# A change to a kernel

A Trainium2 kernel in raw Bass. Each change is traced through the code before it is run; then its result is given, and at the end why.

## The inputs

From the reference program:

~~~python
kernel_name = 'mk_gnn_resnorm_d1_gnn_r8_0f5931'
_drawn_inputs = setup_inputs
def setup_inputs(seed: int=0):
    np.random.seed(seed)
    _w = jnp.asarray
    def _rec_inputs():
        import jax
        import jax.numpy as jnp
        _gk = jax.random.key(seed)
        x = -0.0003713 + 1 * jax.random.normal(jax.random.fold_in(_gk, 1), (6250, 256), jnp.float32)
        src = jax.random.randint(jax.random.fold_in(_gk, 2), (200000,), 0, 6250, jnp.int32)
        dst = jnp.minimum((6250 * jax.random.uniform(jax.random.fold_in(_gk, 3), (200000,)) ** 2.0).astype(jnp.int32), 49999)
        _o = jnp.argsort(dst, stable=True)
        src = src[_o]
        dst = dst[_o]
        return (x, src, dst)
    x, src, dst = _rec_inputs()
    def _L0_gnn_setup():
        import jax, jax.numpy as jnp
        import numpy as np
        N = 6250
        E = 100000
        D_IN = 256
        D_H = 512
        D_OUT = 256
        key = jax.random.key(seed)
        ks = jax.random.split(key, 12)
        s = lambda d: 1.0 / np.sqrt(d)
        x = jax.random.normal(ks[0], (N, D_IN), dtype=jnp.float32)
        edge_index = jax.random.randint(ks[1], (2, E), 0, N, dtype=jnp.int64)
        W_rel = jax.random.uniform(ks[2], (D_IN, D_H), jnp.float32, -s(D_IN), s(D_IN))
        b_rel = jax.random.uniform(ks[3], (D_H,), jnp.float32, -s(D_IN), s(D_IN))
        W_root = jax.random.uniform(ks[4], (D_IN, D_H), jnp.float32, -s(D_IN), s(D_IN))
        W_ih = jax.random.uniform(ks[5], (4 * D_H, D_H), jnp.float32, -s(D_H), s(D_H))
        W_hh = jax.random.uniform(ks[6], (4 * D_H, D_H), jnp.float32, -s(D_H), s(D_H))
        b_ih = jax.random.uniform(ks[7], (4 * D_H,), jnp.float32, -s(D_H), s(D_H))
        b_hh = jax.random.uniform(ks[8], (4 * D_H,), jnp.float32, -s(D_H), s(D_H))
        W_fc = jax.random.uniform(ks[9], (D_H, D_OUT), jnp.float32, -s(D_H), s(D_H))
        b_fc = jax.random.uniform(ks[10], (D_OUT,), jnp.float32, -s(D_H), s(D_H))
        return {'x': x, 'edge_index': edge_index, 'W_rel': W_rel, 'b_rel': b_rel, 'W_root': W_root, 'W_ih': W_ih, 'W_hh': W_hh, 'b_ih': b_ih, 'b_hh': b_hh, 'W_fc': W_fc, 'b_fc': b_fc}
    _L0_gnn_all = _L0_gnn_setup()
    _L0_gnn_in = {k: v for k, v in _L0_gnn_all.items() if k in ('W_rel', 'b_rel', 'W_root', 'W_ih', 'W_hh', 'b_ih', 'b_hh', 'W_fc', 'b_fc')}
    del _L0_gnn_all
    return {'x': x, 'src': src, 'dst': dst, 'L0_gnn_W_rel': _L0_gnn_in['W_rel'], 'L0_gnn_b_rel': _L0_gnn_in['b_rel'], 'L0_gnn_W_root': _L0_gnn_in['W_root'], 'L0_gnn_W_ih': _L0_gnn_in['W_ih'], 'L0_gnn_W_hh': _L0_gnn_in['W_hh'], 'L0_gnn_b_ih': _L0_gnn_in['b_ih'], 'L0_gnn_b_hh': _L0_gnn_in['b_hh'], 'L0_gnn_W_fc': _L0_gnn_in['W_fc'], 'L0_gnn_b_fc': _L0_gnn_in['b_fc']}
def setup_inputs(seed=0):
    import zlib
    import numpy as np
    out = dict(_drawn_inputs(seed))
    spreads = {}
    factors = {'L0_gnn_b_rel': 36.09, 'L0_gnn_b_ih': 8.0, 'L0_gnn_b_hh': 8.0}
    for name, (base, spread) in spreads.items():
        noise = np.random.default_rng([zlib.crc32(name.encode()), seed]).standard_normal(out[name].shape)
        drawn = base * np.exp(spread * noise) if base else spread * noise
        out[name] = jnp.asarray(drawn.astype(out[name].dtype))
    for name, factor in factors.items():
        out[name] = (out[name] * factor).astype(out[name].dtype)
    return out
~~~

## The kernel

This version passes the check below. Parts that the changes do not touch are left out, as marked.

~~~python
from contextlib import ExitStack
import concourse.bass as bass
from concourse import mybir
N_NODES, N_EDGES = 6250, 200000
D_IN, D_H, D_OUT = 256, 512, 256
P = 128
# ... lines 7 to 19 stand in the diff
X_BATCHES = SRC_HI // X_BATCH
# ... lines 21 to 32 stand in the diff
HIGH_BITS = -4096
XR = 5
X_PIECES = N_NODES // TN // XR
KI, KH = D_IN // P, D_H // P
# ... lines 37 to 40 left out
T_MORE, T_STEPS, T_GROUP0, W_LO, W_N = 0, 64, 65, 128, 256
T_COLS = 384
def gnn_kernel(nc, x, xT, xb, srcT, dstT, dstq, w_rel, w_root, w_ihT, w_fc, b_rel, b_ih, b_hh, b_fc, out):
    f32, f32r, i32, bf16, f16 = mybir.dt.float32, mybir.dt.float32r, mybir.dt.int32, mybir.dt.bfloat16, mybir.dt.float16
    ALU, ACT, AX = mybir.AluOpType, mybir.ActivationFunctionType, mybir.AxisListType
    ds = bass.ds
    x_parts = nc.dram_tensor("x_parts", (N_NODES, D_ROW), f32, kind="Internal").ap()
    with ExitStack() as ctx:
        def sb(name, shape, dt=f32):
            return ctx.enter_context(nc.sbuf_tensor(name, shape, dt))
        def pb(name, shape, dt=f32):
            return ctx.enter_context(nc.psum_tensor(name, shape, dt))
# ... lines 53 to 63 stand in the diff
        zero_bf = sb("zero_bf", [P, 512], bf16)
        src_sb = sb("src_sb", [P, CHUNK_COLS], i32)
        dst_f = sb("dst_f", [P, CHUNK_COLS])
        src_lo = sb("src_lo", [P, CHUNK_COLS], f16)
        key = sb("key", [P, CHUNK_COLS])
        chunk_stat = sb("chunk_stat", [QP, 2, QPC + 1])
# ... lines 70 to 87 stand in the diff
        mv = sb("mv", [TN, 2, 2])
        ve = sb("ve", [TN, 2])
        std = sb("std", [TN, 2])
        r0 = sb("r0", [TN, 2])
        nt = sb("nt", [TN, 2])
        rstd = sb("rstd", [TN, 2])
        wrel_sb = sb("wrel_sb", [P, KI, D_H])
        wroot_sb = sb("wroot_sb", [P, KI, D_H])
# ... lines 96 to 101 left out
        bfc_sb = sb("bfc_sb", [TN, D_OUT])
        rows_f = rows[:, :, :].bitcast(f32)
# ... lines 104 to 107 left out
        x_in = [flat[0:TN, x_at + i * XR * D_IN:x_at + (i + 1) * XR * D_IN].rearrange("p (r d) -> p r d", r=XR) for i in range(3)]
        x_at += 3 * XR * D_IN
        x_out = [flat[0:TN, x_at + i * XR * D_ROW:x_at + (i + 1) * XR * D_ROW].rearrange("p (r h d) -> p r h d", r=XR, h=2) for i in range(2)]
        x_pieces = x.rearrange("(p r) d -> p r d", p=TN)
        x_parts_pieces = x_parts.rearrange("(p r) (h d) -> p r h d", p=TN, h=2)
        flat_a = adj[:, :, :].rearrange("p k n -> p (k n)")
        below = flat_a[0:QP, 0:WINDOWS * QPC]
        counts = flat_a[0:QP, 7400:7400 + 2 * TILES + 2 * WINDOWS + 1]
# ... lines 116 to 121 stand in the diff
        ps_win = pb("ps_win", [P, 512])
        ps_blk = [pb(f"ps_blk{b}", [P, 512]) for b in range(BANKS)]
        ps_tr = pb("ps_tr", [P, 512])
# ... lines 125 to 132 left out
        const_made = sem("const_made")
        setup = sem("setup")
        counts_ready = sem("counts_ready")
        counted = sem("counted")
        table_ready = sem("table_ready")
        gate_bias_ready = sem("gate_bias_ready")
        idx_copied = sem("idx_copied")
# ... lines 140 to 149 stand in the diff
        xs_used = sem("xs_used")
        agg_done = sem("agg_done")
        low_copied = sem("low_copied")
        agg_evac = sem("agg_evac")
        tr_done = sem("tr_done")
# ... lines 155 to 174 left out
        def _(sp):
# ... lines 176 to 181 left out
            sp.sem_inc(gathered, RING)
# ... lines 183 to 194 left out
            steps = sp.value_load(table[0:1, T_STEPS:T_STEPS + 1], min_val=2, max_val=MAX_STEPS)
            with sp.Fori(0, (steps + (RING - 1)) // RING) as r:
                for k in range(RING):
                    for j in range(QC):
                        sp.wait_ge(landed[k][j], r * 16 + 16)
                    sp.sem_inc(gathered, 1)
        @block.gpsimd
        def _(pool):
            g = nc.gpsimd
            imprecise = dict(allow_small_or_imprecise_dtypes=True)
            for nodes, base in ((tile_first, FIRST_TILE * TN), (tile_end, (FIRST_TILE + 1) * TN)):
                g.iota(nodes[:, :], pattern=[[TN, TILES]], base=base, channel_multiplier=0, **imprecise).then_inc(const_made, 1)
            for nodes, base, unit in ((win_first, 0, WN), (win_end, WN, WN), (win_key, 0, WCOLS)):
# ... lines 208 to 214 stand in the diff
            g.affine_select(out=ident[:, :], in_=ident[:, :], compare_op=ALU.not_equal, fill=1.0, base=0,
                            pattern=[[-1, P]], channel_multiplier=1).then_inc(const_made, 1)
            pool.wait_ge(table_ready, 1)
            pool.wait_ge(edges_in, 32)
            steps = pool.value_load(table[0:1, T_STEPS:T_STEPS + 1], min_val=2, max_val=MAX_STEPS)
            group0 = pool.value_load(table[0:1, T_GROUP0:T_GROUP0 + 1], min_val=0, max_val=2 * STEPS)
            def copy_indices(s, k):
                chunk = pool.snap(((s + group0) % STEPS) * QC, min_val=0, max_val=(STEPS - 1) * QC)
                g.tensor_copy(idx[:, k, :], src_sb[:, ds(chunk, QC)]).then_inc(idx_copied, 1)
            copy_indices(pool.snap(0 * steps), 0)
            for i in range(2):
                pool.wait_ge(piece_out[i], 16 * X_PIECES // 2)
            with pool.Fori(0, (steps + (RING - 1)) // RING) as r:
                for k in range(RING):
                    s = pool.snap(r * RING + k)
                    pool.wait_ge(gathered, s + 2)
                    copy_indices(pool.snap(s + 1), (k + 1) % RING)
                    pool.wait_ge(idx_copied, s + 1)
                    pool.wait_ge(steps_summed, s + 1)
                    pool.sem_inc(steps_begun, 1)
                    for j in range(QC):
                        g.indirect_dma_start(
                            rows_f[:, k * QC + j, :], None, x_parts,
                            bass.IndirectOffsetOnAxis(ap=idx[:, k, j:j + 1], axis=0)).then_inc(landed[k][j], 16)
            for k in range(RING):
                for j in range(QC):
                    pool.wait_ge(landed[k][j], ((steps + (RING - 1)) // RING) * 16)
        @block.tensor
# ... lines 243 to 251 stand in the diff
            mm(ps_y[0:1, 0:2 * TILES + 2 * WINDOWS + 1], ones[0:QP, :], counts, start=True, stop=True).then_inc(counted, 1)
            pe.wait_ge(table_ready, 1)
            step_0 = pe.alloc_register("step_0")
            visit_0 = pe.alloc_register("visit_0")
            pair_0 = pe.alloc_register("pair_0")
# ... lines 257 to 263 stand in the diff
                                      min_val=1, max_val=MAX_PAIRS)
                    base = pe.snap(pair_0, min_val=0, max_val=WINDOWS * MAX_PAIRS)
                    o = (ps_win, ps_tr)[i % 2][:, 0:WCOLS]
                    pe.wait_ge(win_evac, w + (2 if i == 0 else 1))
                    mm(o, zero_bf[:, 0:P], zero_bf[:, 0:WCOLS], start=True, stop=False)
# ... lines 269 to 278 stand in the diff
            def product_begin(k):
                pe.wait_ge(win_evac, k * GROUP_WINDOWS + (GROUP_WINDOWS + 2))
                mm(product, zero_bf[:, 0:P], zero_bf[:, 0:KI * GN], start=True, stop=False)
            def product_batch(k, i):
                pe.wait_ge(xs_in[i % 2], k * (16 * (4 - i % 2)) + (16 * (i // 2) + 16))
                for b in range(X_BATCH):
                    for c in range(KI):
                        last = mm(ps_win[:, c * GN:(c + 1) * GN], xs[i % 2][:, b, c * P:(c + 1) * P], adj[:, i * X_BATCH + b, :],
                                  start=False, stop=False)
# ... lines 288 to 304 stand in the diff
                                  min_val=1, max_val=STEPS - 1)
# ... lines 306 to 314 stand in the diff
                mm(o, zero_bf[:, 0:TN], zero_bf[:, :], start=False, stop=True).then_inc(agg_done, 1)
            def transposes(t):
                pe.wait_ge(agg_evac, t + 4)
                for a in range(2):
                    for k in range(KI):
                        c = k * GN + a * TN
                        tr = nc.tensor.transpose(ps_tr[:, c:c + TN], agg_n[:, a, k * P:(k + 1) * P], ident[0:TN, 0:TN])
                tr.then_inc(tr_done, 1)
            def hidden(n):
# ... lines 324 to 326 left out
                for m in range(KH):
# ... lines 328 to 334 left out
                    for k in range(KI):
                        last = mm(o, wrel_sb[:, k, m * P:(m + 1) * P], agg_t[:, k, :], start=False, stop=(k == KI - 1))
                    last.then_inc(blk_ready, 1)
            def gates(n, j):
                if j == 0:
                    pe.wait_ge(relu_done, n * KH + KH)
                for which in range(3):
# ... lines 342 to 344 left out
                    o = ps_blk[b % BANKS][:, 0:GN]
                    col = which * D_H + j * P
                    for k in range(KH):
                        last = mm(o, wih_sb[:, k, col:col + P], h_t[:, k, :], start=(k == 0), stop=(k == KH - 1))
                    last.then_inc(blk_ready, 1)
            def last_layer(n):
                pe.wait_ge(y_sum, n + 1)
                for k in range(KH):
                    pe.wait_ge(h2_done, n * KH + (k + 1))
                    for a in range(2):
# ... lines 355 to 361 stand in the diff
                    at = dict((i, b0 + i) for i in range(n_b))
# ... lines 363 to 401 stand in the diff
                turn(n, t=n * 2 - 2 * DENSE)
            for j in range(KH):
                gates(GROUPS - 1, j)
            last_layer(GROUPS - 1)
        @block.scalar
        def _(act):
# ... lines 408 to 410 left out
            act.dma_start(bfc_sb[:, :], b_fc.partition_broadcast(TN)).then_inc(bias_in, 16)
            act.sem_inc(gate_done, GATES)
            act.sem_inc(win_evac, 2)
            x_v = x.rearrange("(g a p) d -> g p a d", a=2, p=TN)
            xT_v = xT.rearrange("(k p) (g n) -> g p k n", p=P, n=GN)
# ... lines 416 to 418 left out
            def load_xt(n, g):
                if not (isinstance(n, int) and n == 0):
                    act.wait_ge(blk_ready, n * BLOCKS - (BLOCKS - KH))
                act.dma_start(x_t[:, :, :], xT_v[ds(g, 1), :, :, :].squeeze(0)).then_inc(xt_in, 16)
            def load_xn(n, g):
                act.wait_ge(y_sum, n + 1)
                act.dma_start(x_n[:, :, :], x_v[ds(g, 1), :, :, :].squeeze(0)).then_inc(xn_in, 16)
            def load_batch(k, i):
                act.wait_ge(xs_used, k * X_BATCHES + max(i + 1, 2))
                act.dma_start(xs[i % 2][:, :, :], xb_v[:, i * X_BATCH:(i + 1) * X_BATCH, :]).then_inc(xs_in[i % 2], 16)
            def windows(w0, n_windows, first_node):
                for i in range(n_windows):
                    act.wait_ge(win_done, w0 + (i + 1))
                    c = first_node + i * WN
                    nc.scalar.activation(adj[:, :, c:c + WN].rearrange("p k d -> p d k"),
                                         (ps_win, ps_tr)[i % 2][:, 0:WCOLS].rearrange("p (d k) -> p d k", d=WN), ACT.Copy).then_inc(win_evac, 1)
            def copy_low(t, a):
                act.wait_ge(agg_done, t + (a + 1))
                nc.scalar.activation(agg_n[:, a, :], ps_agg[a][0:TN, D_IN:D_ROW], ACT.Copy).then_inc(low_copied, 1)
            def sums_t(n, ps):
                act.wait_ge(tr_done, n + 1)
                nc.scalar.activation(agg_t[:, :, :].rearrange("p k n -> p (k n)"), ps[:, 0:KI * GN], ACT.Copy).then_inc(tr_evac, 1)
            def relu(n):
                for m in range(KH):
                    act.wait_ge(blk_ready, n * BLOCKS + (m + 1))
                    nc.scalar.activation(h_t[:, m, :], ps_blk[m % BANKS][:, 0:GN], ACT.Relu, bias=brel_sb[:, m:m + 1]).then_inc(relu_done, 1)
            def tanh_cell(n, j):
                act.wait_ge(cell_done, n * KH + (j + 1))
                nc.scalar.activation(sig_i[:, j, :], tanh_g[:, j, :], ACT.Tanh).then_inc(tanh_c_done, 1)
            def gates(n, j):
                for which, (dst, bias, fn) in enumerate(((sig_i, bias_i, ACT.Sigmoid), (tanh_g, bias_g, ACT.Tanh),
# ... lines 450 to 452 left out
                    nc.scalar.activation(dst[:, j, :], ps_blk[b % BANKS][:, 0:GN], fn,
# ... lines 454 to 458 left out
            def deviation(n):
                act.wait_ge(var_ready, n + 1)
                nc.scalar.activation(std[:, :], ve[:, :], ACT.Sqrt).then_inc(std_ready, 1)
# ... lines 462 to 468 stand in the diff
                    if b0 == 0:
                        load_batch(k, 0)
                        load_batch(k, 1)
                    at = dict((i, b0 + i + 2) for i in range(n_b) if b0 + i + 2 < X_BATCHES)
                load_xt(n, g)
                if g1 is not None:
                    load_xn(n - 1, g1)
                if g2 is not None:
                    deviation(n - 2)
                if t is not None:
                    copy_low(t, 0)
                for j in range(KH):
# ... lines 481 to 525 stand in the diff
            load_xn(n - 1, n - 1)
            deviation(n - 2)
            store(n - 2, n - 2)
# ... lines 529 to 534 left out
        def _(dve):
            dve.sem_inc(y_sum, 1)
            dve.sem_inc(agg_evac, 2)
            v = nc.vector
            n_setup = [0]
            def link(ins):
                n_setup[0] += 1
                ins.then_inc(setup, 1)
                dve.wait_ge(setup, n_setup[0])
            def split(i):
                dve.wait_ge(piece_in[i % 3], 16 * (i // 3) + 16)
                if i >= 2:
                    dve.wait_ge(piece_out[i % 2], 16 * (i // 2))
                link(v.tensor_scalar(x_out[i % 2][:, :, 0, :].bitcast(i32), x_in[i % 3].bitcast(i32), HIGH_BITS, None, ALU.bitwise_and))
                v.tensor_tensor(x_out[i % 2][:, :, 1, :], x_in[i % 3], x_out[i % 2][:, :, 0, :], ALU.subtract).then_inc(piece_split, 1)
# ... lines 550 to 552 left out
            v.tensor_reduce(chunk_stat[:, 0, 0:QPC], dstq_sb, AX.X, ALU.max).then_inc(setup, 1)
            v.tensor_reduce(chunk_stat[:, 1, 0:QPC], dstq_sb, AX.X, ALU.min).then_inc(setup, 1)
            v.tensor_reduce(chunk_stat[:, 1, QPC:QPC + 1], dst_next, AX.X, ALU.min).then_inc(setup, 1)
            n_setup[0] += 3
            dve.wait_ge(setup, n_setup[0])
            dve.wait_ge(const_made, 6)
# ... lines 559 to 568 left out
            v.tensor_reduce(counts[:, col:col + 1], below[:, 0:QPC], AX.X, ALU.add).then_inc(counts_ready, 1)
# ... lines 570 to 573 left out
            FLAG, LO, HI, END, GAP, BAD = 0, 1, 2, 3, 4, 5
            lo, hi = row[:, LO, 0:TILES], row[:, HI, 0:TILES]
# ... lines 576 to 590 left out
            link(v.tensor_scalar(row[:, FLAG, 2:3], flag, float(STEPS - 1), None, ALU.mult))
            link(v.tensor_scalar(row[:, FLAG, 3:4], flag, float(CHUNKS), None, ALU.mult))
            link(v.tensor_scalar(row[:, FLAG, 4:5], flag, float(MAX_STEPS), None, ALU.mult))
            link(v.tensor_scalar(gap, gap, plain, None, ALU.mult))
            v.tensor_scalar(table[:, T_MORE:T_MORE + TILES], gap, row[:, FLAG, 2:3], None, ALU.add).then_inc(setup, 1)
            v.tensor_scalar(table[:, T_GROUP0:T_GROUP0 + 1], ends[:, 0:1], float(STEPS - 1), plain, ALU.add, ALU.mult).then_inc(setup, 1)
            v.tensor_tensor(row[:, BAD, 0:1], ends[:, TILES:TILES + 1], ends[:, 0:1], ALU.subtract).then_inc(setup, 1)
            n_setup[0] += 3
            dve.wait_ge(setup, n_setup[0])
            link(v.tensor_scalar(row[:, BAD, 0:1], row[:, BAD, 0:1], 1.0, plain, ALU.add, ALU.mult))
            link(v.tensor_tensor(table[:, T_STEPS:T_STEPS + 1], row[:, BAD, 0:1], row[:, FLAG, 4:5], ALU.add))
            lo, hi = row[:, LO, 0:WINDOWS], row[:, HI, 0:WINDOWS]
            first, past = ps_y[0:1, 2 * TILES:2 * TILES + WINDOWS], ps_y[0:1, 2 * TILES + WINDOWS:2 * TILES + 2 * WINDOWS]
            link(v.tensor_scalar(lo, first, float(CHUNKS - 1), None, ALU.min))
# ... lines 605 to 612 stand in the diff
            dve.sem_inc(table_ready, 1)
            split(2)
            dve.wait_ge(edges_in, 32)
            v.tensor_copy(dst_f[:, :], dst_i).then_inc(setup, 1)
            v.tensor_scalar(src_part, src_sb[:, :], P - 1, None, ALU.bitwise_and).then_inc(setup, 1)
            v.tensor_scalar(src_high, src_sb[:, :], P.bit_length() - 1, None, ALU.logical_shift_right).then_inc(setup, 1)
            n_setup[0] += 3
            dve.wait_ge(setup, n_setup[0])
            split(3)
            link(v.tensor_copy(src_lo[:, :], src_part))
            link(v.scalar_tensor_tensor(key[:, :], dst_f[:, :], float(SRC_HI), src_high, ALU.mult, ALU.add))
            dve.wait_ge(bias_in, 16 * 4)
            v.tensor_tensor(bg_sb[:, :], bih_sb[:, :], bhh_sb[:, :], ALU.add).then_inc(gate_bias_ready, 1)
            dve.wait_ge(const_made, 9)
            split(4)
            group0 = dve.value_load(table[0:1, T_GROUP0:T_GROUP0 + 1], min_val=0, max_val=2 * STEPS)
            low = dve.alloc_register("low")
            step_0 = dve.alloc_register("step_0")
            visit_0 = dve.alloc_register("visit_0")
            pair_0 = dve.alloc_register("pair_0")
# ... lines 633 to 671 stand in the diff
            def add_high(t, a):
                dve.wait_ge(low_copied, t + (a + 1))
                v.tensor_tensor(agg_n[:, a, :], ps_agg[a][0:TN, 0:D_IN], agg_n[:, a, :], ALU.add).then_inc(agg_evac, 1)
            def cell(n, j):
                dve.wait_ge(gate_done, n * GATES + (GATES + 3 * j + 2))
                v.tensor_tensor(tanh_g[:, j, :], sig_i[:, j, :], tanh_g[:, j, :], ALU.mult).then_inc(cell_done, 1)
# ... lines 678 to 681 left out
            def norm_stats(n):
                dve.wait_ge(xn_in, n * 16 + 16)
                v.tensor_tensor(x_n[:, :, :], x_n[:, :, :], bfc_sb[:, :].unsqueeze(1).to_broadcast([TN, 2, D_OUT]), ALU.add).then_inc(ln, 1)
# ... lines 685 to 688 left out
                v.tensor_tensor(y[:, :, :], ps_y[0:TN, :].rearrange("p (a n) -> p a n", a=2), x_n[:, :, :], ALU.add).then_inc(y_sum, 1)
# ... lines 690 to 693 left out
                dve.sem_inc(stats_seen, 1)
# ... lines 695 to 697 left out
                v.tensor_scalar(ve[:, :], mv[:, :, 1], EPS, None, ALU.add).then_inc(var_ready, 1)
            def normalise(n):
# ... lines 700 to 702 left out
                v.tensor_tensor(nt[:, :], r0[:, :], r0[:, :], ALU.mult).then_inc(setup, 1)
                dve.wait_ge(setup, n * 4 + (n_setup[0] + 1))
                v.tensor_tensor(std[:, :], nt[:, :], ve[:, :], ALU.mult).then_inc(setup, 1)
                dve.wait_ge(setup, n * 4 + (n_setup[0] + 2))
                v.tensor_scalar(nt[:, :], std[:, :], -0.5, 1.5, ALU.mult, ALU.add).then_inc(setup, 1)
                dve.wait_ge(setup, n * 4 + (n_setup[0] + 3))
                v.tensor_tensor(rstd[:, :], nt[:, :], r0[:, :], ALU.mult).then_inc(setup, 1)
                dve.wait_ge(setup, n * 4 + (n_setup[0] + 4))
# ... lines 711 to 717 stand in the diff
                if back >= 2:
# ... lines 719 to 737 stand in the diff
                    cell(n - 1, 3)
# ... lines 739 to 763 stand in the diff
            n = GROUPS - 1
            turn(n, t=2 * (n - DENSE), end=True)
            normalise(GROUPS - 2)
# ... lines 767 to 808 left out
~~~

## The check

Each version is built for the chip and then run in the instruction-level simulator with its race detector on. The run must end, and the outputs must be finite and agree with the reference within bounds. A version can fail by a data race, a semaphore race, a deadlock, NaN or inf, wrong values, a read of memory that it has not written, or a refusal by the build. The simulator fills memory that was never written with NaN and refuses most reads of bytes that still belong to an earlier tile.

## Change 1, to the kernel above

~~~diff
--- before.py
+++ after.py
@@ -7,13 +7,16 @@
 TN = 125
 GN = 2 * TN
 GROUPS = N_NODES // GN
-DENSE = 4
+DENSE = 3
 FIRST_TILE = 2 * DENSE
 TILES = 2 * (GROUPS - DENSE)
 WN = 10
 GROUP_WINDOWS = GN // WN
 WINDOWS = DENSE * GROUP_WINDOWS
-WINDOW_TURNS = (9, 8, 8)
+EARLY_WINDOWS = 5
+HEAD_TURNS = ((3, 2, 2), (3, 2, 2), (2, 2, 2))
+WINDOW_TURNS = ((3, 3, 3), (3, 3, 2), (3, 3, 2))
+HEAD = len(HEAD_TURNS) + 2
 SRC_HI = -(-N_NODES // P)
 WCOLS = WN * SRC_HI
 X_BATCH = 7
@@ -21,12 +24,11 @@
 PERIOD = 6
 CHUNK = P
 QC = 4
-QW = 2
 CHUNKS = -(-N_EDGES // CHUNK)
 STEPS = -(-CHUNKS // QC)
 CHUNK_COLS = STEPS * QC + QC
 MAX_STEPS = TILES * (STEPS - 1) + 1
-MAX_PAIRS = -(-CHUNKS // QW)
+MAX_PAIRS = STEPS
 QP, QPC = 98, 16
 RING = 6
 D_ROW = 2 * D_IN
@@ -53,11 +55,8 @@
         def sem(name):
             return ctx.enter_context(nc.semaphore(name))
         iota_f = sb("iota_f", [P, P])
-        iota_h = sb("iota_h", [P, WCOLS], f16)
+        iota_h = sb("iota_h", [P, WCOLS, QC], f16)
         tile_first = sb("tile_first", [P, TILES])
-        tile_end = sb("tile_end", [P, TILES])
-        win_first = sb("win_first", [P, WINDOWS])
-        win_end = sb("win_end", [P, WINDOWS])
         win_key = sb("win_key", [P, WINDOWS])
         ident = sb("ident", [P, P])
         ones = sb("ones", [P, 1])
@@ -70,18 +69,20 @@
         table = sb("table", [1, T_COLS], i32)
         idx = sb("idx", [P, RING, QC], i32)
         rows = sb("rows", [P, RING * QC, D_ROW], f32r)
-        onehot = [sb(f"onehot{h}", [P, QC // 2, TN + 1], f32r) for h in range(2)]
-        hot_lo = sb("hot_lo", [P, 2, QW, P], f16)
-        hot_key = sb("hot_key", [P, 2, QW, WCOLS], f16)
+        onehot = sb("onehot", [P, 2 * QC, TN + 1], f32r)
+        rel = sb("rel", [P, 2, QC], f16)
+        hot_lo = sb("hot_lo", [P, 2, P, QC], f16)
+        hot_key = sb("hot_key", [P, 2, WCOLS, QC], f16)
         adj = sb("adj", [P, SRC_HI, GN])
-        xs = [sb(f"xs{i}", [P, X_BATCH, D_IN]) for i in range(2)]
+        xs = [sb("xs", [P, X_BATCH, D_IN])[:, :, :],
+              hot_key[:, :, :, :].rearrange("p s k c -> p (s k c)")[:, 0:2 * X_BATCH * D_IN].bitcast(f32).rearrange("p (b d) -> p b d", b=X_BATCH)]
         agg_n = sb("agg_n", [TN, 2, D_IN])
-        agg_t = sb("agg_t", [P, KI, GN])
         x_t = sb("x_t", [P, KI, GN])
         x_n = sb("x_n", [TN, 2, D_IN])
         h_t = sb("h_t", [P, KH, GN])
         sig_i = sb("sig_i", [P, KH, GN])
         tanh_g = sb("tanh_g", [P, KH, GN])
+        agg_t = tanh_g[:, 0:KI, :]
         sig_o = sb("sig_o", [P, KH, GN])
         y = sb("y", [TN, 2, D_OUT])
         stats = sb("stats", [TN, 2, 6])
@@ -116,6 +117,9 @@
         dst_i = flat_a[:, 4200:4200 + CHUNK_COLS].bitcast(i32)
         row = flat_a[0:1, 2200:2200 + 10 * 128].rearrange("p (r c) -> p r c", r=10)
         row_i = flat_a[0:1, 6144:6144 + 128].bitcast(i32)
+        tile_end = flat_a[:, 11400:11400 + TILES]
+        win_first = flat_a[:, 11500:11500 + WINDOWS]
+        win_end = flat_a[:, 11700:11700 + WINDOWS]
         src_part = flat_a[:, 8190:8190 + CHUNK_COLS].bitcast(i32)
         src_high = flat_a[:, 9800:9800 + CHUNK_COLS].bitcast(i32)
         ps_agg = [pb(f"ps_agg{a}", [P, 512]) for a in range(2)]
@@ -140,10 +144,11 @@
         landed = [[sem(f"landed{k}_{j}") for j in range(QC)] for k in range(RING)]
         gathered = sem("gathered")
         steps_summed = sem("steps_summed")
-        hot_ready = [sem(f"hot_ready{h}") for h in range(2)]
-        hot_used = [sem(f"hot_used{h}") for h in range(2)]
-        pairs_ready = [sem(f"pairs_ready{i}") for i in range(2)]
-        pairs_summed = [sem(f"pairs_summed{i}") for i in range(2)]
+        hot_ready = sem("hot_ready")
+        hot_used = sem("hot_used")
+        rel_made = sem("rel_made")
+        pairs_ready = sem("pairs_ready")
+        pairs_summed = sem("pairs_summed")
         win_done = sem("win_done")
         win_evac = sem("win_evac")
         xs_in = [sem(f"xs_in{i}") for i in range(2)]
@@ -208,7 +213,7 @@
                 g.iota(nodes[:, :], pattern=[[unit, WINDOWS]], base=base, channel_multiplier=0, **imprecise).then_inc(const_made, 1)
             g.memset(ones[:, :], 1.0).then_inc(const_made, 1)
             g.iota(iota_f[:, :], pattern=[[1, P]], base=0, channel_multiplier=0, **imprecise).then_inc(const_made, 1)
-            g.iota(iota_h[:, :], pattern=[[1, WCOLS]], base=0, channel_multiplier=0, **imprecise).then_inc(const_made, 1)
+            g.iota(iota_h[:, :, :], pattern=[[1, WCOLS], [0, QC]], base=0, channel_multiplier=0, **imprecise).then_inc(const_made, 1)
             g.memset(zero_bf[:, :], 0.0).then_inc(const_made, 1)
             g.memset(ident[:, :], 0.0).then_inc(const_made, 1)
             pool.wait_ge(const_made, 10)
@@ -243,9 +248,8 @@
         def _(pe):
             mm = nc.tensor.matmul
             pe.sem_inc(steps_summed, RING)
-            for i in range(2):
-                pe.sem_inc(hot_used[i], 1)
-                pe.sem_inc(pairs_summed[i], 2)
+            pe.sem_inc(hot_used, 2)
+            pe.sem_inc(pairs_summed, 2)
             pe.sem_inc(xs_used, 2)
             pe.wait_ge(const_made, 11)
             pe.wait_ge(counts_ready, 1)
@@ -257,7 +261,7 @@
             pe.reg_mov(step_0, 0)
             pe.reg_mov(visit_0, 0)
             pe.reg_mov(pair_0, 0)
-            def windows(w0, n_windows, part):
+            def windows(w0, n_windows):
                 for i in range(n_windows):
                     w = w0 + i
                     n = pe.value_load(table[0:1, ds(w + W_N, 1)] if not isinstance(w, int) else table[0:1, w + W_N:w + W_N + 1],
@@ -269,10 +273,10 @@
                     with pe.Fori(0, n) as m:
                         s = pe.snap(m + base, min_val=0, max_val=WINDOWS * MAX_PAIRS)
                         half = pe.snap(s % 2, min_val=0, max_val=1)
-                        pe.wait_ge(pairs_ready[part], s + 1)
-                        for j in range(QW):
-                            last = mm(o, hot_lo[:, ds(half, 1), j, :].squeeze(1), hot_key[:, ds(half, 1), j, :].squeeze(1), start=False, stop=False)
-                        last.then_inc(pairs_summed[part], 1)
+                        pe.wait_ge(pairs_ready, s + 1)
+                        for j in range(QC):
+                            last = mm(o, hot_lo[:, ds(half, 1), :, j].squeeze(1), hot_key[:, ds(half, 1), :, j].squeeze(1), start=False, stop=False)
+                        last.then_inc(pairs_summed, 1)
                     pe.reg_add(pair_0, pair_0, n)
                     mm(o, zero_bf[:, 0:P], zero_bf[:, 0:WCOLS], start=False, stop=True).then_inc(win_done, 1)
             product = ps_win[:, 0:KI * GN]
@@ -288,17 +292,15 @@
                 last.then_inc(xs_used, 1)
             def product_end():
                 mm(product, zero_bf[:, 0:P], zero_bf[:, 0:KI * GN], start=False, stop=True).then_inc(tr_done, 1)
-            def visit(o, s, u, first):
+            def visit(o, s, u, half, first=False):
                 slot = pe.snap((s % RING) * QC, min_val=0, max_val=(RING - 1) * QC)
                 pe.wait_ge(gathered, s + (RING + 1))
-                for h in range(2):
-                    pe.wait_ge(hot_ready[h], u + 1)
-                    for j in range(QC // 2):
-                        ins = mm(o, onehot[h][:, j, 0:TN], rows[:, ds(slot + (h * (QC // 2) + j), 1), :].squeeze(1),
-                                 start=(first and h == 0 and j == 0), stop=False)
-                        if h == 0 and j == 0 and not first:
-                            ins.then_inc(steps_summed, 1)
-                    ins.then_inc(hot_used[h], 1)
+                pe.wait_ge(hot_ready, u + 1)
+                for j in range(QC):
+                    ins = mm(o, onehot[:, half * QC + j, 0:TN], rows[:, ds(slot + j, 1), :].squeeze(1), start=(first and j == 0), stop=False)
+                    if j == 0 and not first:
+                        ins.then_inc(steps_summed, 1)
+                ins.then_inc(hot_used, 1)
             def tile_sum(t, a):
                 o = ps_agg[a][0:TN, :]
                 more = pe.value_load(table[0:1, t + (T_MORE + a):t + (T_MORE + a + 1)] if isinstance(t, int) else table[0:1, ds(t + (T_MORE + a), 1)],
@@ -306,9 +308,11 @@
                 s0 = pe.snap(step_0, min_val=0, max_val=MAX_STEPS)
                 u0 = pe.snap(visit_0, min_val=0, max_val=MAX_STEPS + TILES)
                 pe.wait_ge(agg_evac, t + (a + 1))
-                visit(o, s0, u0, True)
-                with pe.Fori(0, more) as i:
-                    visit(o, pe.snap(s0 + i + 1, min_val=1, max_val=MAX_STEPS), pe.snap(u0 + i + 1, min_val=1, max_val=MAX_STEPS + TILES), False)
+                visit(o, s0, u0, 0, first=True)
+                with pe.Fori(0, more, 2) as i:
+                    visit(o, pe.snap(s0 + i + 1, min_val=1, max_val=MAX_STEPS), pe.snap(u0 + i + 1, min_val=1, max_val=MAX_STEPS + TILES), 1)
+                    with pe.If(i + 1 < more):
+                        visit(o, pe.snap(s0 + i + 2, min_val=1, max_val=MAX_STEPS), pe.snap(u0 + i + 2, min_val=1, max_val=MAX_STEPS + TILES), 0)
                 pe.reg_add(step_0, step_0, more)
                 pe.reg_add(visit_0, visit_0, more)
                 pe.reg_add(visit_0, visit_0, 1)
@@ -355,7 +359,7 @@
                         last = mm(ps_y[0:TN, a * D_OUT:(a + 1) * D_OUT], sig_o[:, k, a * TN:(a + 1) * TN],
                                   wfc_sb[:, k, :], start=(k == 0 and a == 0), stop=(k == KH - 1 and a == 1))
                 last.then_inc(y_ready, 1)
-            def turn(n, t=None, first=False, wins=None, batches=None):
+            def turn(n, t=None, first=False, w=None, wins=(0, 0, 0), batches=None):
                 at = {}
                 if batches is not None:
                     k, b0, n_b = batches
@@ -363,39 +367,42 @@
                 if t is not None:
                     tile_sum(t, 0)
                 for j in range(KH):
-                    if j == 2:
-                        if wins is not None:
-                            windows(*wins)
-                        if t is not None:
-                            tile_sum(t, 1)
+                    if j == 2 and t is not None:
+                        tile_sum(t, 1)
                     if j in at:
                         product_batch(k, at[j])
                     if not first:
                         gates(n - 1, j)
+                    if j < 3 and wins[j] > 0:
+                        windows(w, wins[j])
+                        w = w + wins[j]
                 if t is not None:
                     transposes(t)
                 if not first:
                     last_layer(n - 1)
                 hidden(n)
-            windows(0, GROUP_WINDOWS, 0)
-            pe.reg_mov(pair_0, 0)
+            windows(0, EARLY_WINDOWS)
+            w = EARLY_WINDOWS
+            for n, wins in enumerate(HEAD_TURNS):
+                turn(n, t=2 * n, first=(n == 0), w=w, wins=wins)
+                w += sum(wins)
             product_begin(0)
-            turn(0, t=0, first=True, batches=(0, 0, 4))
-            turn(1, t=2, batches=(0, 4, 3))
+            turn(HEAD - 2, t=2 * HEAD - 4, batches=(0, 0, 4))
+            turn(HEAD - 1, t=2 * HEAD - 2, batches=(0, 4, 3))
             with pe.Fori(0, DENSE - 1) as k:
-                n = k * PERIOD + 2
-                t = k * 10 + 4
+                n = k * PERIOD + HEAD
+                t = k * 10 + 2 * HEAD
                 product_end()
                 turn(n)
                 w = k * GROUP_WINDOWS + GROUP_WINDOWS
-                for i, n_windows in enumerate(WINDOW_TURNS):
-                    turn(n + (1 + i), t=t + 2 * i, wins=(w, n_windows, 1))
-                    w = w + n_windows
+                for i, wins in enumerate(WINDOW_TURNS):
+                    turn(n + (1 + i), t=t + 2 * i, w=w, wins=wins)
+                    w = w + sum(wins)
                 k1 = pe.snap(k + 1, min_val=1, max_val=DENSE)
                 product_begin(k1)
                 turn(n + 4, t=t + 6, batches=(k1, 0, 4))
                 turn(n + 5, t=t + 8, batches=(k1, 4, 3))
-            n = 2 + PERIOD * (DENSE - 1)
+            n = HEAD + PERIOD * (DENSE - 1)
             product_end()
             turn(n)
             with pe.Fori(n + 1, GROUPS) as n:
@@ -462,7 +469,7 @@
             def store(n, g):
                 act.wait_ge(out_ready, n + 1)
                 act.dma_start(out_v[ds(g, 1), :, :, :].squeeze(0), y[:, :, :]).then_inc(y_free, 16)
-            def turn(n, g, g1=None, g2=None, t=None, wins=None, batches=None):
+            def turn(n, g, g1=None, g2=None, t=None, w=None, wins=(0, 0, 0), node=0, batches=None):
                 at = {}
                 if batches is not None:
                     k, b0, n_b = batches
@@ -481,45 +488,49 @@
                     if j == 2:
                         if g2 is not None:
                             store(n - 2, g2)
-                        if wins is not None:
-                            windows(*wins)
                         if t is not None:
                             copy_low(t, 1)
                     if g1 is not None:
                         gates(n - 1, j)
+                    if j < 3 and wins[j] > 0:
+                        windows(w, wins[j], node)
+                        w = w + wins[j]
+                        node += wins[j] * WN
                     if j in at:
                         load_batch(k, at[j])
                 sums_t(n, ps_win if t is None else ps_tr)
                 relu(n)
             act.wait_ge(gate_bias_ready, 1)
-            for i in range(0, GROUP_WINDOWS):
-                act.wait_ge(win_done, i + 1)
-                nc.scalar.activation(adj[:, :, i * WN:(i + 1) * WN].rearrange("p k d -> p d k"),
-                                     (ps_win, ps_tr)[i % 2][:, 0:WCOLS].rearrange("p (d k) -> p d k", d=WN), ACT.Copy).then_inc(win_evac, 1)
-            turn(0, DENSE, t=0, batches=(0, 0, 4))
-            turn(1, DENSE + 1, DENSE, t=2, batches=(0, 4, 3))
+            windows(0, EARLY_WINDOWS, 0)
+            w = EARLY_WINDOWS
+            for n, wins in enumerate(HEAD_TURNS):
+                g = DENSE + n
+                turn(n, g, g - 1 if n >= 1 else None, g - 2 if n >= 2 else None, t=2 * n, w=w, wins=wins, node=w * WN)
+                w += sum(wins)
+            g = DENSE + HEAD - 2
+            turn(HEAD - 2, g, g - 1, g - 2, t=2 * HEAD - 4, batches=(0, 0, 4))
+            turn(HEAD - 1, g + 1, g, g - 1, t=2 * HEAD - 2, batches=(0, 4, 3))
             with act.Fori(0, DENSE - 1) as k:
-                n = k * PERIOD + 2
-                t = k * 10 + 4
-                g = k * 5 + (DENSE + 2)
+                n = k * PERIOD + HEAD
+                t = k * 10 + 2 * HEAD
+                g = k * 5 + (DENSE + HEAD)
                 dense = act.snap(k * 1, min_val=0, max_val=DENSE)
                 turn(n, dense, g - 1, g - 2)
                 w = k * GROUP_WINDOWS + GROUP_WINDOWS
                 node = 0
-                before = (dense, g - 1)
-                for i, n_windows in enumerate(WINDOW_TURNS):
-                    turn(n + (1 + i), g + i, before[0], before[1], t=t + 2 * i, wins=(w, n_windows, node))
-                    before = (g + i, before[0])
-                    w = w + n_windows
-                    node += n_windows * WN
+                earlier = (dense, g - 1)
+                for i, wins in enumerate(WINDOW_TURNS):
+                    turn(n + (1 + i), g + i, earlier[0], earlier[1], t=t + 2 * i, w=w, wins=wins, node=node)
+                    earlier = (g + i, earlier[0])
+                    w = w + sum(wins)
+                    node += sum(wins) * WN
                 k1 = act.snap(k + 1, min_val=1, max_val=DENSE)
                 turn(n + 4, g + 3, g + 2, g + 1, t=t + 6, batches=(k1, 0, 4))
                 turn(n + 5, g + 4, g + 3, g + 2, t=t + 8, batches=(k1, 4, 3))
-            n = 2 + PERIOD * (DENSE - 1)
-            g = DENSE + 2 + 5 * (DENSE - 1)
-            turn(n, DENSE - 1, g - 1, g - 2)
-            turn(n + 1, g, DENSE - 1, g - 1, t=2 * (g - DENSE))
-            turn(n + 2, g + 1, g, DENSE - 1, t=2 * (g + 1 - DENSE))
+            n = HEAD + PERIOD * (DENSE - 1)
+            turn(n, DENSE - 1, n - 1, n - 2)
+            turn(n + 1, n + 1, DENSE - 1, n - 1, t=2 * (n + 1 - DENSE))
+            turn(n + 2, n + 2, n + 1, DENSE - 1, t=2 * (n + 2 - DENSE))
             with act.Fori(n + 3, GROUPS) as n:
                 turn(n, n, n - 1, n - 2, t=n * 2 - 2 * DENSE)
             n = GROUPS
@@ -605,8 +616,8 @@
             link(v.scalar_tensor_tensor(hi, lo, 1.0, past, ALU.add, ALU.max))
             link(v.tensor_scalar(hi, hi, row[:, FLAG, 3:4], None, ALU.max))
             link(v.tensor_scalar(lo, lo, plain, None, ALU.mult))
-            link(v.scalar_tensor_tensor(row_i[:, 0:WINDOWS], hi, float(QW - 1), lo, ALU.add, ALU.subtract))
-            v.tensor_scalar(table[:, W_N:W_N + WINDOWS], row_i[:, 0:WINDOWS], QW.bit_length() - 1, None, ALU.logical_shift_right).then_inc(setup, 1)
+            link(v.scalar_tensor_tensor(row_i[:, 0:WINDOWS], hi, float(QC - 1), lo, ALU.add, ALU.subtract))
+            v.tensor_scalar(table[:, W_N:W_N + WINDOWS], row_i[:, 0:WINDOWS], QC.bit_length() - 1, None, ALU.logical_shift_right).then_inc(setup, 1)
             v.tensor_copy(table[:, W_LO:W_LO + WINDOWS], lo).then_inc(setup, 1)
             n_setup[0] += 2
             dve.wait_ge(setup, n_setup[0])
@@ -633,39 +644,40 @@
             dve.reg_mov(step_0, 0)
             dve.reg_mov(visit_0, 0)
             dve.reg_mov(pair_0, 0)
-            def window(w, part):
+            def window(w):
                 static = isinstance(w, int)
                 dve.reg_load(low, table[0:1, w + W_LO:w + W_LO + 1] if static else table[0:1, ds(w + W_LO, 1)])
                 n = dve.value_load(table[0:1, w + W_N:w + W_N + 1] if static else table[0:1, ds(w + W_N, 1)], min_val=1, max_val=MAX_PAIRS)
                 base = dve.snap(pair_0, min_val=0, max_val=WINDOWS * MAX_PAIRS)
                 with dve.Fori(0, n) as m:
                     s = dve.snap(m + base, min_val=0, max_val=WINDOWS * MAX_PAIRS)
-                    c = dve.snap(m * QW + dve.snap(low), min_val=0, max_val=CHUNKS - 1 + QW)
+                    c = dve.snap(m * QC + dve.snap(low), min_val=0, max_val=CHUNKS - 1 + QC)
                     half = dve.snap(s % 2, min_val=0, max_val=1)
-                    dve.wait_ge(pairs_summed[part], s + 1)
-                    v.tensor_tensor(hot_lo[:, ds(half, 1), :, :].squeeze(1), iota_h[:, 0:P].unsqueeze(1).to_broadcast([P, QW, P]),
-                                    src_lo[:, ds(c, QW)].unsqueeze(2).to_broadcast([P, QW, P]), ALU.is_equal)
-                    for j in range(QW):
-                        ins = v.tensor_scalar(hot_key[:, ds(half, 1), j, :].squeeze(1), iota_h[:, :],
-                                              win_key[:, w:w + 1] if static else win_key[:, ds(w, 1)], key[:, ds(c + j, 1)], ALU.add, ALU.is_equal)
-                    ins.then_inc(pairs_ready[part], 1)
+                    dve.wait_ge(pairs_summed, s + 1)
+                    v.tensor_scalar(rel[:, ds(half, 1), :].squeeze(1), key[:, ds(c, QC)], win_key[:, w:w + 1] if static else win_key[:, ds(w, 1)],
+                                    None, ALU.subtract).then_inc(rel_made, 1)
+                    v.tensor_tensor(hot_lo[:, ds(half, 1), :, :].squeeze(1), iota_h[:, 0:P, :],
+                                    src_lo[:, ds(c, QC)].unsqueeze(1).to_broadcast([P, P, QC]), ALU.is_equal)
+                    dve.wait_ge(rel_made, s + 1)
+                    v.tensor_tensor(hot_key[:, ds(half, 1), :, :].squeeze(1), iota_h[:, :, :],
+                                    rel[:, ds(half, 1), :].to_broadcast([P, WCOLS, QC]), ALU.is_equal).then_inc(pairs_ready, 1)
                 dve.reg_add(pair_0, pair_0, n)
-            def visit(t, s, u):
+            def visit(t, s, u, half, first):
                 c = dve.snap(((s + group0) % STEPS) * QC, min_val=0, max_val=(STEPS - 1) * QC)
                 nodes = tile_first[:, t:t + 1] if isinstance(t, int) else tile_first[:, ds(t, 1)]
-                for h in range(2):
-                    dve.wait_ge(hot_used[h], u + 1)
-                    v.scalar_tensor_tensor(onehot[h][:, :, 0:TN], iota_f[:, 0:TN].unsqueeze(1).to_broadcast([P, QC // 2, TN]), nodes,
-                                           dst_f[:, ds(c + h * (QC // 2), QC // 2)].unsqueeze(2).to_broadcast([P, QC // 2, TN]),
-                                           ALU.add, ALU.is_equal).then_inc(hot_ready[h], 1)
+                dve.wait_ge(hot_used, u + (2 if first else 1))
+                v.scalar_tensor_tensor(onehot[:, 0:QC, 0:TN] if first else onehot[:, ds(half * QC, QC), 0:TN],
+                                       iota_f[:, 0:TN].unsqueeze(1).to_broadcast([P, QC, TN]), nodes,
+                                       dst_f[:, ds(c, QC)].unsqueeze(2).to_broadcast([P, QC, TN]), ALU.add, ALU.is_equal).then_inc(hot_ready, 1)
             def first_visit(t):
-                visit(t, dve.snap(step_0, min_val=0, max_val=MAX_STEPS), dve.snap(visit_0, min_val=0, max_val=MAX_STEPS + TILES))
+                visit(t, dve.snap(step_0, min_val=0, max_val=MAX_STEPS), dve.snap(visit_0, min_val=0, max_val=MAX_STEPS + TILES), 0, True)
             def other_visits(t):
                 more = dve.value_load(table[0:1, t + T_MORE:t + T_MORE + 1] if isinstance(t, int) else table[0:1, ds(t + T_MORE, 1)], min_val=1, max_val=STEPS - 1)
                 s0 = dve.snap(step_0, min_val=0, max_val=MAX_STEPS)
                 u0 = dve.snap(visit_0, min_val=0, max_val=MAX_STEPS + TILES)
                 with dve.Fori(0, more) as i:
-                    visit(t, dve.snap(s0 + i + 1, min_val=1, max_val=MAX_STEPS), dve.snap(u0 + i + 1, min_val=1, max_val=MAX_STEPS + TILES))
+                    visit(t, dve.snap(s0 + i + 1, min_val=1, max_val=MAX_STEPS), dve.snap(u0 + i + 1, min_val=1, max_val=MAX_STEPS + TILES),
+                          dve.snap((i + 1) % 2, min_val=0, max_val=1), False)
                 dve.reg_add(step_0, step_0, more)
                 dve.reg_add(visit_0, visit_0, more)
                 dve.reg_add(visit_0, visit_0, 1)
@@ -711,7 +723,10 @@
                 for a in range(2):
                     ins = v.tensor_scalar(y[:, a, :], y[:, a, :], mv[:, a, 0:1], rstd[:, a:a + 1], ALU.subtract, ALU.mult)
                 ins.then_inc(out_ready, 1)
-            def turn(n, back=2, t=None, wins=None, end=False):
+            def windows(w, n_windows):
+                for i in range(n_windows):
+                    window(w + i if isinstance(w, int) else dve.snap(w + i, min_val=0, max_val=WINDOWS - 1))
+            def turn(n, back=2, t=None, w=None, wins=(0, 0, 0), end=False):
                 if t is not None:
                     other_visits(t)
                     first_visit(t + 1)
@@ -719,19 +734,22 @@
                     normalise(n - 2)
                 if t is not None:
                     add_high(t, 0)
+                if wins[0] > 0:
+                    windows(w, wins[0])
                 if back >= 1:
                     cell(n - 1, 0)
+                if wins[1] > 0:
+                    windows(w + wins[0], wins[1])
+                if back >= 1:
                     cell(n - 1, 1)
                     out_gate(n - 1, 0)
-                if wins is not None:
-                    w, n_windows = wins
-                    for i in range(n_windows):
-                        window(dve.snap(w + i, min_val=0, max_val=WINDOWS - 1), 1)
                 if t is not None:
                     other_visits(t + 1)
                     if not end:
                         first_visit(t + 2)
                     add_high(t, 1)
+                if wins[2] > 0:
+                    windows(w + (wins[0] + wins[1]), wins[2])
                 if back >= 1:
                     cell(n - 1, 2)
                     out_gate(n - 1, 1)
@@ -739,25 +757,28 @@
                     out_gate(n - 1, 2)
                     out_gate(n - 1, 3)
                     norm_stats(n - 1)
-            for i in range(GROUP_WINDOWS):
-                window(i, 0)
-                if 5 + i < X_PIECES:
-                    split(5 + i)
-            dve.reg_mov(pair_0, 0)
+            for i in range(EARLY_WINDOWS):
+                window(i)
+                split(5 + i)
             first_visit(0)
-            turn(0, back=0, t=0)
-            turn(1, back=1, t=2)
+            w = EARLY_WINDOWS
+            for n, wins in enumerate(HEAD_TURNS):
+                turn(n, back=min(n, 2), t=2 * n, w=w, wins=wins)
+                w += sum(wins)
+            turn(HEAD - 2, t=2 * HEAD - 4)
+            turn(HEAD - 1, t=2 * HEAD - 2)
             with dve.Fori(0, DENSE - 1) as k:
-                n = k * PERIOD + 2
-                t = k * 10 + 4
+                n = k * PERIOD + HEAD
+                t = k * 10 + 2 * HEAD
                 turn(n)
+                dve.wait_ge(xs_used, k * X_BATCHES + (X_BATCHES + 2))
                 w = k * GROUP_WINDOWS + GROUP_WINDOWS
-                for i, n_windows in enumerate(WINDOW_TURNS):
-                    turn(n + (1 + i), t=dve.snap(t + 2 * i, min_val=0, max_val=TILES - 2), wins=(w, n_windows))
-                    w = w + n_windows
+                for i, wins in enumerate(WINDOW_TURNS):
+                    turn(n + (1 + i), t=dve.snap(t + 2 * i, min_val=0, max_val=TILES - 2), w=w, wins=wins)
+                    w = w + sum(wins)
                 turn(n + 4, t=dve.snap(t + 6, min_val=0, max_val=TILES - 2))
                 turn(n + 5, t=dve.snap(t + 8, min_val=0, max_val=TILES - 2))
-            n = 2 + PERIOD * (DENSE - 1)
+            n = HEAD + PERIOD * (DENSE - 1)
             turn(n)
             with dve.Fori(n + 1, GROUPS - 1) as n:
                 turn(n, t=dve.snap(n * 2 - 2 * DENSE, min_val=0, max_val=TILES - 2))
~~~

### Trace

1. Hunks in order.
 - Constants: `DENSE` 4→3, `EARLY_WINDOWS=5`, `HEAD_TURNS`, `WINDOW_TURNS` as triples, `HEAD=5`, `QW` gone, `MAX_PAIRS=STEPS`.
 - `iota_h` gains a trailing QC axis; `tile_end`, `win_first`, `win_end` move into `flat_a` (`adj`) at 11400, 11500, 11700.
 - `onehot` becomes one tensor with 2*QC slots; `rel` is new; `hot_lo` and `hot_key` have QC innermost; `xs[1]` aliases `hot_key`; `agg_t` aliases `tanh_g[:, 0:2]`.
 - Semaphores `hot_*` and `pairs_*` are merged; `rel_made` is new.
 - PE, ScalarE and VectorE loops: windows are spread over head turns, with the visit halves and an `xs_used` wait.

2. Constants. GROUPS=25, TILES=44, WINDOWS=75. SRC_HI=49, WCOLS=490. `HEAD_TURNS` sums are 7, 7, 6 = 20, plus 5 = 25. `WINDOW_TURNS` sums are 9, 8, 8 = 25. Turns: 5 + 6*2 = 17, then `turn(17)` dense, then 18..24. Tiles: the head uses t=0..8. The loop has t = k*10+10, reaching 28 at k=1, and n=18 needs t=36-6=30. Each k uses 4 windows-and-one... the turns n+1, n+2, n+3 use t, t+2, t+4, and n+4, n+5 use t+6, t+8: five turns, so k=1 covers 20..28. The next is 30, and n=24 gives 42, tiles 42 and 43. All 44 are covered.

3. Table columns. `T_MORE` 0..43, `T_STEPS`=64, `W_LO`=128..202, `W_N`=256..330. These fit 384. CHUNKS=1563, STEPS=391, CHUNK_COLS=1568.

4. Aliases in `adj`, which has 49*250=12250 columns. `tile_end` is 11400..11443, `win_first` 11500..11574, `win_end` 11700..11774. `src_high` is 9800..11367, ending below 11400. `src_part` is 8190..9757. `below` is 0..2399 (WINDOWS*QPC=75*16=1200), `counts` starts at 7400 with 239 columns. Do the x pieces overlap? N_NODES//TN=50 rows, XR=5, X_PIECES=10. `flat` and `x_at` stand in omitted lines, so whether `x_in` lives in `rows` or elsewhere is not shown. The iotas write these columns before any count is made, and window evacuation into `adj` comes later.

5. Does the first `adj` evacuation overwrite data in use? `windows(0, EARLY_WINDOWS, 0)` on ScalarE writes columns c..c+9 for every k, spread across `adj`, including parts of `src_part`, `src_high`, `dst_i`, `win_first` and `win_end`. It waits for `win_done` 1, which follows `pairs_ready` from VectorE after `key`, `src_lo` and `dst_f` are made. `win_first` and `win_end` are read in the count stage, before `table_ready`. The order closes.

6. Float16 exactness. `rel` = key − win_key in f16. `key` = dst*49+src_high, up to 306249, fp32 exact. The ALU computes in fp32 and the result is rounded to f16. Values 0..489 are exact below 2048. Could an outside value round to 0..489? Integers beyond 489 stay exact to 2048 and larger round to at least 2048; negative ones stay negative. Could one overflow? `c` begins at a window's first chunk and a chunk holds sorted edges; `dst = 6250*u^2`. The window's QC group can reach keys beyond it. Edges per node at high dst: density 200000/(2*sqrt(6250*dst)); for windows with node <750, about 46 or more edges per node at 750 (200000/(2*sqrt(6250*750))≈46). A group of 512 edges spans about 11 nodes, key difference near 600. The flag path `row[:, FLAG, 3:4]` is the fallback: when the input is unsorted the window scans all chunks, differences reach 306250, above 65504, giving inf in f16. That only matters if the flag is raised; `dst` is sorted by argsort here. Padding columns beyond 1563 are read only near the end.

7. Chunks use layout columns by 128 partitions: column c, partition p. `lo` = min(first, CHUNKS-1), n=(hi-lo+3)>>2. Because windows start at any `low`, c up to 1562+4 = 1566 with QC=4 reads to 1566+3=1569? For live data the windows stop near node 750, c far below 1563. `min_val/max_val` of `c` is CHUNKS-1+QC=1566, and a static bound check would reach 1570 against CHUNK_COLS=1568. Earlier the maximum was 1564 + width 2 = 1566. Is the bound checked at build?

8. Test that. CHUNK_COLS = 391*4+4 = 1568. `key[:, ds(c, QC)]` with c max 1566 gives an end at 1570. A builder that checks `ds` against declared maxima would refuse. Other uses: `table[0:1, ds(w + W_N, 1)]` with w unsnapped shows no bound. `tile_first[:, ds(t,1)]` at t and t+1, with t's max TILES-2, fits. `ds(chunk, QC)` maximum (STEPS-1)*QC=1560, fits. `hot_*` halves fit. `onehot[:, ds(half * QC, QC)]` max 4, fits 8. CHUNKS-1+QC = 1563-1+4 = 1566. The possible true maximum is m*4+low: the declared one exceeds by 2. Whether the builder compares a declared maximum with the shape is unknown behaviour, and the verdict does not rest on it. The run's own values are far below.

9. Merged `pairs`: PE adds 2, VectorE waits `s+1`. s=0: 2≥1; s=1: 2≥2; s=2 needs 3, after pair 0 is summed. Halves alternate with global s. `pair_0` is no longer reset, both sides alike. `rel_made` wait s+1 covers the same-engine read; it is incremented once per s. `rel` half s%2 is rewritten at s+2 after pairs_summed for s, so its reader is done.

10. `hot` halves. VectorE first visit writes half 0 with wait u+2; PE added 2. First visit u=0: 2≥2 holds. Others: i=0 uses half 1, wait u+1. Tile with more=1: u0 half 0, u1 half 1; the next first visit u2 half 0 needs hot_used≥4, so u1 used. With more=2: u2 half 0, next first u3 half 0 waits 5, u2 used. First use with wait u+2 means all previous used. The next u+1 half 1 waits u+2 (u1=u+1), i.e. all up to u-1: fine. PE halves: i=0 half 1, i+1 half 0, matching (i+1)%2. Does VectorE ahead deadlock? `other_visits(t)`, then `first_visit(t+1)` waits all of tile t summed; PE sums those before anything else needed from VectorE.

11. Turn order. PE: tile_sum(t,0), gates(n-1,0), windows wins[0], gates 1, windows wins[1], tile_sum(t,1), gates 2, windows wins[2], gates 3. VectorE: other_visits(t), first_visit(t+1), normalise, add_high, windows 0, cell 0, windows 1, cell 1, out_gate 0, other_visits(t+1), first_visit(t+2) (waits for t+1 all used), add_high, windows 2. ScalarE: copy_low(t,0), gates 0, windows 0, gates 1, windows 1, store, copy_low(t,1), gates 2, windows 2. PE gate block banks wait on ScalarE evacuation, not on windows. VectorE windows 0 before cell 0: PE gates(0) need h_t and banks; no cycle. PE windows wait `win_evac`, w+2 or w+1.

12. Window banks: each windows call uses `(ps_win, ps_tr)[i % 2]`, restarting at ps_win. `win_evac` starts 2; i=0 waits w+2, all w previous evacuated; i=1 waits w+1+1 = w+2. Hence window w-1 evacuated; bank ps_tr's last user covered. i≥1 requires total w_i-1 evacuated, i.e. two back. ps_tr also serves transposes: `transposes` write ps_tr after windows in the turn. In `windows` calls the last window may sit in ps_tr (counts 2: i=1). `transposes` waits only `agg_evac` t+4. ScalarE's `agg_evac` increments come from VectorE add_high(t,1), and ps_tr's evacuation is by ScalarE.

13. Does PE overwrite ps_tr before ScalarE copies its window? In the head turns wins[2]=2, the last in ps_tr; then gates(n-1,3), transposes. PE gates 3 waits on banks: omitted wait line (`gate_done`), and last_layer comes after transposes. For turn 0, first=True, no gates: after windows(w,2), transposes(0) waits agg_evac≥4 only. add_high(0,1) on VectorE precedes VectorE's windows 2, so that wait holds before window 11 is even made. PE order: mm final stop into ps_tr, then a transpose into ps_tr immediately, while ScalarE has yet to read it. In the passing code windows ran before tile_sum(t,1), whose `agg_evac` t+4 required ScalarE's `copy_low(t,1)`, queued after the windows' copies. That chain is now gone: copy_low(t,1) precedes windows 2.

14. HEAD_TURNS[0]=(3,2,2): windows 5,6,7 | 8,9 | 10,11. Window 11, i=1, bank ps_tr. ScalarE waits win_done 12, then reads ps_tr; PE's transpose follows in order at once. The transposes write columns 0..124, 125..249 and so on of rows 0..127, inside the read 0:490. Nothing orders ScalarE's read before them. Does a later wait intervene? `transposes` quotes only `pe.wait_ge(agg_evac, t + 4)`, printed in full; VectorE is past add_high(0,1). The loop shares the pattern: WINDOW_TURNS third entry 3, 2, 2; in the loop gates(n-1,3) may wait, yet turn 0 has none.

15. Remaining: `xs[1]` alias of hot_key, 3584 fp32 in 2*490*4 = 3920 f16 = 1960 fp32 words? 2*X_BATCH*D_IN = 3584 f16 elements = 1792 fp32 = 7*256. Fits. ScalarE's load into xs[1] is gated by xs_used 2 initially, but after ScalarE's window copies, so the last pair's matmuls are done via win_done. VectorE waits xs_used before windows. `agg_t` alias of tanh_g: sums_t(n) waits tr_done, while VectorE `cell(n-1,0..1)` and ScalarE tanh read tanh_g[0:2]; tr_done implies agg_evac t+4 after cell 0 and 1, and ScalarE's own tanh_cell precedes in part. hidden(n) finishes before gates(n) writes it.

16. Weighing: the ps_tr write-after-read in turn 0 has no ordering wait and falls on every schedule. The Trainium skill's PSUM page states TensorE write and ScalarE read of one bank and quadrant at once is an error. The declared maximum 1566 in step 7 is a lesser build risk. The forecast is a race on ps_tr between transposes and window 11's evacuation.

Verdict before the run: it fails with a data race (chance of passing: 7 in 100).

### Result

The version failed with a data race.

~~~text
PsumBankConflict: PSUM bank conflict (core 0): Activation READ(ps_tr) and the earlier PE WRITE(ps_tr) both use PSUM bank 6, partitions 0-31, and nothing orders them: the earlier instruction is PE instruction #367 and engine Activation is only synchronized with PE instructions through #363.
Prior Instruction I-1744 :  PE Matmult out=[dt.float32@ps_tr_set+375:[[512, 128], [1, 125]]] in=[dt.float32@ident_set:[[128, 125], [1, 125]], dt.float32@agg_n_set+384:[[512, 125], [1, 128]]] start_tensor_calc=True stop_tensor_calc=True is_transpose=True tile_size=(128, 128) tile_position=(0, 0)  update:S[tr_done]++1
Current Instruction I-10388 : ACT Activation wait:S[win_done]>=12 out=[dt.float32@adj_set+110:[[12250, 128], [1, 10], [250, 49]]] in=[dt.float32@ps_tr_set:[[512, 128], [1, 490]], 0, 1, 0] func=ActivationFunctionType.Copy  update:S[win_evac]++1
~~~

## Trying a fix

Steps 13 and 14 found this fault. The message's Activation with `win_done` >= 12 is window 11's copy from `ps_tr`, and PE instruction #367 is a transpose of turn 0. PE must wait on `win_evac` for the turn's last window; both loop and head share `turn`.

~~~diff
--- before.py
+++ after.py
@@ -377,4 +377,6 @@
                         windows(w, wins[j])
                         w = w + wins[j]
+                if wins[2] > 0:
+                    pe.wait_ge(win_evac, w + 2)
                 if t is not None:
                     transposes(t)
~~~

After its windows, `w` counts every window so far, and `win_evac` starts at 2, so `w + 2` means all copies out of both banks are done. ScalarE reaches those copies without needing the transposes, so no wait cycle appears. The head and loop turns are both covered. The remaining risk lies in later turns the run never reached, above all the interleaving of `tanh_cell` with three windows and the new aliases, which partly rest on left-out lines. Chance of passing: 77 in 100.

The patched version produced NaN or inf.

~~~text
output 0 (6250, 256): relative error nan (under 2e-2 is asked for); farthest at (4250, 0): nan for -0.03485710173845291; 64000 of 1600000 elements are not finite
~~~

### A second try, on top of the first

The run shows the first fault gone: the race is no longer reported, and a second fault it hid now shows. The 64000 bad elements are 250 rows of 256, which is one group, and row 4250 opens group 17. In ScalarE's tail, `n` is 5 + 6 * 2 = 17. Turn 16 is the last of the loop, with `g + 4` = 13 + 4 = 17, and turn 15 has 16. The rewritten call `turn(n, DENSE - 1, n - 1, n - 2)` names 16 and 15 for them, and the next call stores turn 16 under `n - 1` = 16. So nothing writes group 17, group 15 is overwritten, and turn 16 loads the wrong `x_n`. The old `g - 1` and `g - 2` became `n - 1` and `n - 2`, though `g` is 18. The repair has to name `n` and `n - 1`, then `n`.

~~~diff
--- before.py
+++ after.py
@@ -531,6 +531,6 @@
                 turn(n + 5, g + 4, g + 3, g + 2, t=t + 8, batches=(k1, 4, 3))
             n = HEAD + PERIOD * (DENSE - 1)
-            turn(n, DENSE - 1, n - 1, n - 2)
-            turn(n + 1, n + 1, DENSE - 1, n - 1, t=2 * (n + 1 - DENSE))
+            turn(n, DENSE - 1, n, n - 1)
+            turn(n + 1, n + 1, DENSE - 1, n, t=2 * (n + 1 - DENSE))
             turn(n + 2, n + 2, n + 1, DENSE - 1, t=2 * (n + 2 - DENSE))
             with act.Fori(n + 3, GROUPS) as n:
~~~

Turns 15 and 16 now load and store groups 16 and 17, so each of the 25 groups is stored once. The head, the loop and the later tail calls recount correctly, and the tiles of turn 18 start at 30 as before. No semaphore count changes. The run already ended with every other row finite; the remaining risk is a wrong value elsewhere that the NaN hid, which looks small. Chance of passing: 92 in 100.

The patched version passed the check.

The pass confirms the wait together with the group arguments, and the NaN run tested the wait alone: the race was not reported there. No third fault is shown; the patched version was not run on a chip. That all 25 groups are stored rests, for the last one, on the left-out lines 529 to 534, and the pass bears it out.

The patch cures both faults. After three windows, the last in `ps_win`, `w + 2` also awaits a copy that the transposes do not need. Moving `wins[2]` before `tile_sum(t, 1)` on PE, and in the matching places on VectorE and ScalarE, would bring the old chain back; on PE alone it would deadlock, since VectorE makes those windows only after `add_high(t, 1)`. That was not run.

## Why change 1 failed

Accesses of two engines to one PSUM bank and quadrant must be ordered; here TensorE's next write to `ps_tr` must wait until ScalarE has copied out the window in it. The rule comes from the message and the Trainium skill's PSUM page.

In the passing kernel the windows stood before `tile_sum(t, 1)`, and ScalarE copied them before `copy_low(t, 1)`, so the wait on `agg_evac` covered the copies. A chip would be harmed: the transposes can overwrite uncopied window counts, and simultaneous access by two engines to one bank and quadrant is an error.

The second fault has its own rule: the load of `x_n` and the store must name the group of the turn they serve.

The trace in hindsight. Steps 13 and 14 decided it, with the right pair and the lost chain.

- Step 4, "`below` is 0..2399": 75 * 16 = 1200, so 0..1199.
- Step 8, "the declared one exceeds by 2": what exceeds by 2 is the declared end of the read, 1566 + 4 = 1570, against `CHUNK_COLS` = 1568.
- Step 12, "ScalarE's `agg_evac` increments": after the initial 2, VectorE's `add_high` makes them.
- Step 14, "inside the read 0:490": the last transpose block covers 375..499.
- Step 15, "3584 fp32": the alias is 3584 f16, or 1792 fp32, as its own end says. Its `agg_evac` argument for `agg_t` also does not cover turns without t.

Step 2 checked tiles but not the group arguments after the loop, so it missed the misplaced stores that the NaN run showed. The patched version keeps the declared maximum 1566 of steps 7 and 8 and builds, which settles that doubt. Step 4's placement of the x pieces rests on left-out lines.

To carry over. When work on a shared PSUM bank moves past a wait that used to cover its evacuation, check that the bank's next writer still waits for the copy. When the group arguments of the turns after a loop are rewritten, here from `g` to `n`, recompute them from the loop's last turns.
